# A change to a kernel

A Trainium2 kernel in raw Bass. Each change is traced through the code before it is run; then its result is given, and at the end why.

## The inputs

From the reference program:

~~~python
kernel_name = 'mk_xattn_ffn_d1_seqx_r8_fb1ef3'
~~~

The reference program's inputs, by name, type and shape:

~~~text
x: float32 [16, 128, 128]
ctx_1024: float32 [16, 128, 128]
mask_BxS2_if1: int32 [16, 128]
L0_xattn_Wq: float32 [128, 128]
L0_xattn_Wk: float32 [128, 128]
L0_xattn_Wv: float32 [128, 128]
L0_xattn_Wo: float32 [128, 128]
L0_ffn_wg: float32 [8, 128]
L0_ffn_w1: float32 [8, 256, 128]
L0_ffn_w3: float32 [8, 256, 128]
L0_ffn_w2: float32 [8, 128, 256]
~~~

## The kernel

This version passes the check below. Parts that the changes do not touch are left out, as marked.

~~~python
from contextlib import ExitStack
import numpy as np
import concourse.bass as bass
from concourse import mybir
F32 = mybir.dt.float32
F32R = mybir.dt.float32r
I32 = mybir.dt.int32
ALU = mybir.AluOpType
ACT = mybir.ActivationFunctionType
X = mybir.AxisListType.X
P = 128
B, S, D = 16, 128, 128
H, HD = 16, 8
NG, NJ = 4, 4
R = 32
QB = 4
NQ = B // QB
T = QB * S
E, I = 8, 256
NB = E * I // P
SCALE = float(HD) ** -0.5
NEG = -1.0e9 / SCALE
# ... lines 23 to 33 stand in the diff
PAIRS = 2 * B * S
IN_RANGE = "counts are at most the capacity of a region, and the table ends in a minimum with the last row or expert"
XR, GR, YR = 15, 3, 14
def split_constant(v):
    bits = np.float32(v).view(np.uint32)
    hi = np.uint32(bits & np.uint32(0xFFFFF000)).view(np.float32)
    return float(hi), float(np.float32(np.float32(v) - hi))
C_ID, C_CQ, C_CK, C_ONE, C_HEAD, C_BATCH, C_LOW, C_BIAS = 0, 128, 129, 130, 132, 148, 152, 216
C_TRI, C_ALL, C_BASE, C_FULL, C_UPTO, C_IDS, C_STEP, C_TILE = 344, 472, 600, 608, 632, 888, 888 + 2 * B, 904 + 2 * B
C_N = C_TILE + NT
C_PAD, C_END = C_N, C_N + RW
def constants():
# ... lines 46 to 59 left out
    c[:, C_ALL:C_ALL + P] = 1.0
    c[:, C_FULL:C_FULL + NC] = CT * np.arange(NC)
    for e in range(E):
        c[:, C_BASE + e] = REG * e
    for m in range(2 * E):
        c[:, C_UPTO + 2 * E * m:C_UPTO + 2 * E * m + m + 1] = 1.0
        c[:, C_STEP + m] = 0.0 if m == 2 * E - 1 else -(E - 1) * I if m == E - 1 else I
    for b in range(B):
        for k in range(2):
            c[:, C_IDS + 2 * b + k] = (k * B + b) * S + p
    c[:, C_TILE:C_TILE + NT] = np.arange(NT)
    c[:, C_PAD + D] = np.int32(PAIRS).view(np.float32)
    hi, lo = split_constant(NEG)
    for j in range(NJ):
        c[0, C_BIAS + R * j + 24] = hi
        c[0, C_BIAS + R * j + 25] = lo
# ... lines 76 to 84 stand in the diff
    order = [("V", 0), ("xT", 0)]
    for u in range(NQ):
        if u:
            order += [("V", u), ("MT", u - 1)]
        order += [("st", u, k) for k in range(2 * NG)]
        order += [("xT", u + 1)] if u + 1 < NQ else [name for tick in EARLY_FILLS for name in EARLY_FILLS[tick]]
    order += [("MT", NQ - 1)]
    for tick in range(-1, NG * (QB + 1)):
        order += last_fills(tick)
    order += END_FILLS
    slot, bank_of, turn, used = {}, {}, {}, {}
    alternate = 0
    for n, name in enumerate(order):
# ... lines 98 to 100 left out
        elif name in END_FILLS:
# ... lines 102 to 112 left out
def program(nc, x, ctx_in, mask, Wq, Wk, Wv, Wo, wg, w1, w3, w2, consts, xg, ys, out):
    slot, bank_of, turn, uses = slot_order()
    with ExitStack() as stack:
        def sb(name, shape, dt=F32):
            return stack.enter_context(nc.sbuf_tensor(name, shape, dt))
        def sem(name):
            return stack.enter_context(nc.semaphore(name))
        cst = sb("cst", [P, C_N])
        ident = cst[:, C_ID:C_ID + P]
        x_all = sb("x_all", [P, B, D])
        ctx_all = sb("ctx_all", [P, B, D])
        rows2 = sb("rows2", [P, 2, QB, 2, RW])
        shared = rows2[:, :, :, :, :].rearrange("p s b k c -> p (s b k c)")
        keep = shared[:, 0:2 * T].rearrange("p (s t) -> p s t", s=2)
        mask_i = shared[:, 2 * T:3 * T].bitcast(I32)
        xn = shared[:, 3 * T:4 * T].rearrange("p (b d) -> p b d", d=D)
        nokeep = sb("nokeep", [P, 2, T], F32R)
# ... lines 130 to 135 left out
        cum = sb("cum", [P, B + 1, E])
        which = sb("which", [P, QB, 2, E])
        place = sb("place", [P, QB, E])
        spread = sb("spread", [P, QB, 2, E])
        rows_i = sb("rows_i", [P, B, 2], I32)
        wgt = sb("wgt", [P, B, 2])
        cnt = sb("cnt", [P, E])
# ... lines 143 to 148 stand in the diff
        step = sb("step", [P, 2 * E])
        tab = sb("tab", [P, 2, NT], I32)
        pad = sb("pad", [P, E], I32)
        bias_w = sb("bias_w", [P, P], F32R)
        ones_b = sb("ones_b", [P, QB, P], F32R)
# ... lines 154 to 158 left out
        x_hi = sb("x_hi", [P, T], F32R)
        x_lo = sb("x_lo", [P, T], F32R)
        ck_hi = sb("ck_hi", [P, T], F32R)
        ck_lo = sb("ck_lo", [P, T], F32R)
        cT = sb("cT", [P, T])
        ck = sb("ck", [P, T])
        st_hi = sb("st_hi", [P, SH, T], F32R)
        st = sb("st", [P, 2, 2, NG, T], F32R)
# ... lines 167 to 178 left out
        lg = sb("lg", [P, QB, E])
# ... lines 180 to 199 left out
        x2s = [cT, ck]
# ... lines 201 to 203 left out
        line = m_hl[:, :, :].rearrange("p a m -> p (a m)")
# ... lines 205 to 236 left out
        sel_ready = sem("sel_ready")
        rows_ready, wgt_ready = sem("rows_ready"), sem("wgt_ready")
        sent = [[sem(f"sent{q}_{k}") for k in range(2)] for q in range(NQ)]
        tab_ready = sem("tab_ready")
# ... lines 241 to 247 left out
        work_full = sem("work_full")
# ... lines 249 to 299 left out
        def three_times(w):
            return w.rearrange("p k (h d) -> p (k h) d", d=HD).unsqueeze(2).to_broadcast([P, 2 * H, 3, HD])
        block = stack.enter_context(nc.Block())
        @block.sync
        def _(sp):
# ... lines 305 to 316 left out
            def block_diagonal(k, n):
# ... lines 318 to 323 left out
                for j in range(2 if k and n == 0 else NJ):
                    rows = slice(R * j, R * (j + 1))
                    sp.dma_start(bd_slot(k, n)[rows, :, j, :].bitcast(F32), st[rows, u % 2, k, :, b * S:(b + 1) * S].bitcast(F32)
                                 ).then_inc((kbd_ready if k else qbd_ready)[n % 3], 16)
            for u in range(NQ + 1):
                if u == NQ:
                    sp.wait_ge(work_full, slot["V", NQ - 1] + 1)
# ... lines 331 to 341 left out
            def fill_pads():
                sp.wait_ge(pad_ready, 1)
                sp.dma_start(xg[E * REG:E * REG + CT, :], consts[:, C_PAD:C_PAD + RW]).then_inc(padded, 16)
                _, at = nc.values_load_multi_w_load_instructions(pad[0:1, :], [mybir.EngineType.SP], min_val=0, max_val=E * REG - CT,
                                                                 skip_runtime_bounds_check_because=IN_RANGE)
# ... lines 347 to 368 stand in the diff
                sp.dma_start(xt[n % XR], xg[bass.ds(rows[n], CT), :]).then_inc(in_t[n % XR], 16)
            def results_back(count):
                for k in range(YR):
                    sp.wait_ge(ysb_out[k], 16 * ((count - 1 - k) // YR + 1))
            results_back(FIRST_TILES)
            for q in range(3):
                for k in range(2):
                    start = (k * NQ + q) * T
                    sp.dma_start(got[:, k, QB * q:QB * (q + 1), :],
                                 ys[start:start + T, :].rearrange("(b p) d -> p b d", p=P)).then_inc(in_g[q], 16)
            results_back(NT)
            for half in range(2):
                for k in range(2):
                    b = QB * (NQ - 1) + half * QB // 2
                    start = k * B * S + b * S
                    sp.dma_start(got[:, k, b:b + QB // 2, :],
                                 ys[start:start + T // 2, :].rearrange("(b p) d -> p b d", p=P)).then_inc(in_last[half], 16)
# ... lines 386 to 388 left out
            for half in range(2):
                b = half * QB // 2
                sp.wait_ge(o_ready, NQ + half)
                sp.dma_start(out_d[NQ - 1][:, b:b + QB // 2, :], o_sb[:, QB * (NQ - 1) + b:QB * (NQ - 1) + b + QB // 2, :]).then_inc(out_done, 16)
            sp.wait_ge(out_done, 16 * (NQ + 1))
# ... lines 394 to 400 stand in the diff
            col = []
            def claim(name):
                if turn[name]:
                    pe.wait_ge(into_sbuf(name), turn[name])
                return work_bank(name)
            def split_product(o, w_parts, m_parts, extra=None):
# ... lines 407 to 409 left out
                for k, (w, m) in enumerate(pairs):
                    last = nc.tensor.matmul(o, w, m, start=(k == 0), stop=(k == len(pairs) - 1))
                return last
            def transpose4(name, pieces):
                o = claim(name)
                for k, piece in enumerate(pieces):
                    last = nc.tensor.transpose(o[0:piece.shape[1], P * k:P * k + piece.shape[0]], piece,
                                               ident[0:piece.shape[0], 0:piece.shape[0]])
                last.then_inc(work_full, 1)
            pe.wait_ge(in_c, 16)
            def heads_by_query(n):
                pe.wait_ge(oT_ready, n + 1)
                for half in range(2):
                    last = nc.tensor.transpose(ob[n % 2][:, (2 + half) * P:(3 + half) * P], oT[:, n % 2, half * P:(half + 1) * P], ident)
                last.then_inc(oq_full, 1)
# ... lines 425 to 432 left out
            def fill(name):
                kind, q = name
                if kind == "x2T":
                    pe.wait_ge(xn_ready, QB * (NQ + q + 1))
                    transpose4(name, [sent_rows(q)[:, b, 0, 0:D] for b in range(QB)])
                if kind == "lg":
                    o = claim(name)
                    if q == 0:
                        pe.wait_ge(in_wg, 16)
                    taken(pe, ("x2T", q))
                    for b in range(QB):
                        last = nc.tensor.matmul(o[:, b * E:(b + 1) * E], x2s[q % 2][:, b * S:(b + 1) * S], wgT[:, :], start=True, stop=True)
                    last.then_inc(work_full, 1)
                if kind == "rk":
                    o = claim(name)
                    pe.wait_ge(sel_ready, q + 1)
                    nc.tensor.matmul(o[:, 0:QB * E], cst[:, C_TRI:C_TRI + P], sel[:, :, :].rearrange("p b e -> p (b e)"),
                                     start=True, stop=False)
                    nc.tensor.matmul(o[:, 0:QB * E], cst[:, C_ALL:C_ALL + P], cum[:, QB * q:QB * (q + 1), :].rearrange("p b e -> p (b e)"),
# ... lines 452 to 458 stand in the diff
            def transpose_maxima(u):
                pe.wait_ge(mhl_ready, u + 1)
                transpose4(("MT", u), [m_hl[:, :, :].rearrange("p a m -> p (a m)")])
            def context_values(u):
# ... lines 463 to 466 left out
                for b in range(QB):
                    last = nc.tensor.matmul(o[:, b * D:(b + 1) * D], ctxT[:, u, b * S:(b + 1) * S], wvT[:, :], start=True, stop=True)
                last.then_inc(work_full, 1)
            def front(u):
                if u >= 2:
                    heads_by_query(QB * (u - 1) - 1)
                if u == NQ:
                    transpose_maxima(u - 1)
                    for name in last_fills(-1)[:3]:
                        fill(name)
                    heads_by_dim(QB * (u - 1) - 1)
                    project_out(QB * (u - 1) - 1)
                    for name in last_fills(-1)[3:]:
                        fill(name)
# ... lines 481 to 485 left out
                for k, (is_k, g) in enumerate(stacks(u)):
# ... lines 487 to 501 left out
                    if is_k:
                        last = split_product(o[:, :], parts, (ck_hi[:, :], ck_lo[:, :]), (bias_w[:, :], nokeep[:, u % 2, :]))
                    else:
                        last = split_product(o[:, :], parts, (x_hi[:, :], x_lo[:, :]))
                    last.then_inc(work_full, 1)
            def values(n):
# ... lines 508 to 511 left out
                for half in range(2):
                    pe.wait_ge(prob_ready, NG * n + 2 * half + 2)
                    for i in range(2):
                        for j in range(NJ):
                            last = nc.tensor.matmul(ob[n % 2][R * j:R * (j + 1), half * P:(half + 1) * P],
# ... lines 517 to 519 left out
                last.then_inc(o_full, 1)
# ... lines 521 to 580 left out
            def hidden(n):
# ... lines 582 to 586 left out
                nc.tensor.matmul(both, t_lo[n % 2], first_high[:, :, bass.ds(col[n], I)], start=True, stop=False)
                nc.tensor.matmul(both, t_hi[n % 2], first_high[:, :, bass.ds(col[n], I)], start=False, stop=False)
                for k in range(2):
                    last = nc.tensor.matmul(h[:, k * I:(k + 1) * I], t_hi[n % 2], first_low[k][:, bass.ds(col[n], I)],
                                            start=False, stop=(k == 1))
                last.then_inc(h_full, 1)
            def turn_hidden(n):
# ... lines 594 to 596 left out
                for c in range(2):
                    last = nc.tensor.transpose(gb[n % 2][:, c * P:(c + 1) * P], gg[n % 2][:, c * P:(c + 1) * P], ident)
                last.then_inc(gT_full, 1)
            def down(n):
                pe.wait_ge(glo_ready, n + 1)
                if n == 0:
                    pe.wait_ge(x2_done, B)
# ... lines 604 to 606 left out
                for c in range(2):
                    w = second[:, :, bass.ds(col[n] + c * P, D)]
                    nc.tensor.matmul(o, g_hi[n % GR][:, c * P:(c + 1) * P], w, start=(c == 0), stop=False)
                    last = nc.tensor.matmul(o, g_lo[n % GR][:, c * P:(c + 1) * P], w, start=False, stop=(c == 1))
                last.then_inc(down_done, 1)
            heads_by_query(B - 1)
            col += columns(7, 11)
            heads_by_dim(B - 1)
            col += columns(11, 13)
            project_out(B - 1)
            col += columns(13, NTS[0])
# ... lines 618 to 621 left out
            for n in range(NT + 3):
                if n + 1 < NT:
                    turn_tile(n + 1)
                if n < NT:
# ... lines 626 to 628 left out
                if 1 <= n < NT + 1:
                    turn_hidden(n - 1)
                if n == 0:
                    fill(("x2T", NQ - 1))
                if n == 1:
                    fill(("lg", NQ - 1))
# ... lines 635 to 641 stand in the diff
        def _(act):
            def copy(o, i):
                return nc.scalar.activation(o, i, ACT.Copy)
            def full(name):
                act.wait_ge(work_full, slot[name] + 1)
            act.dma_start(cst[:, :], consts[:, 0:C_N]).then_inc(in_c, 16)
# ... lines 648 to 650 left out
            def clear_diagonal(k):
                act.wait_ge(in_c, 16)
                nc.scalar.activation(bd[:, k, :], cst[:, C_ID:C_ID + 1].to_broadcast([P, NG * NJ * P]), ACT.Copy, scale=0.0
# ... lines 654 to 669 left out
            def take_weights(k):
                if k == 0:
                    act.wait_ge(in_w13, 32)
                    act.wait_ge(s1_full, NG * B)
                if k == NB // 2:
                    act.wait_ge(in_w2, 16)
                    act.wait_ge(s2_full, NG * (B - 2))
                copy(wt_hi[k // 4][:, 4 * (k % 4):4 * (k % 4) + 4, :].rearrange("p k c -> p (k c)"),
                     raw[k // 4][:, 512 * (k % 4):512 * (k % 4 + 1)]).then_inc(whi_ready, 1)
            def prepare(q):
                full(("x2T", q))
                if q >= 2:
                    act.wait_ge(work_full, slot["lg", q - 2] + 1)
                    act.wait_ge(rows_ready, q - 1)
                copy(x2s[q % 2][:, :], work_bank(("x2T", q))[:, :]).then_inc(into_sbuf(("x2T", q)), 1)
# ... lines 685 to 687 left out
            def next_tokens(u, step):
# ... lines 689 to 691 left out
                if step == 3 and u < NQ:
# ... lines 693 to 697 left out
            for u in range(NQ + 1):
# ... lines 699 to 701 left out
                if u < NQ:
# ... lines 703 to 709 left out
                    for i in range(2):
                        last = copy(dst[:, :, i, :, HD * i:HD * (i + 1)], src[:, :, i, :, :])
                    last.then_inc(into_sbuf(("V", u)), 1)
                    for k, (is_k, g) in enumerate(stacks(u)):
# ... lines 714 to 724 left out
                        else:
                            i = nc.scalar.activation(st_hi[:, n % SH, :], src, ACT.Identity, bias=cst[:, C_ONE:C_ONE + 1])
# ... lines 727 to 729 left out
                for b in range(QB + 1 if u else 0):
                    for g in range(NG):
                        if b == QB and u < NQ:
                            next_tokens(u + 1, g)
                        if b >= 2 and g == 0:
                            take_heads(QB * (u - 1) + b - 2)
                        if b >= 2 and g == 2:
                            take_normalised(QB * (u - 1) + b - 2)
                        if u == NQ:
                            for name in last_fills(NG * b + g - 1):
                                if name[0] == "x2T":
                                    prepare(name[1])
                            if (b, g) == (2, 0):
                                squash(2)
                        if u == NQ - 1:
                            if (b, g) in ((1, 1), (3, 1)):
                                prepare(b // 2)
                            if (b, g) in ((2, 2), (4, 3)):
                                squash(b // 3)
                        if b < QB:
                            n = QB * (u - 1) + b
# ... lines 751 to 764 left out
            take_heads(B - 1)
            nc.scalar.activation(unused[:, :], cst[:, C_ONE:C_ONE + 1], ACT.Silu)
            take_normalised(B - 1)
# ... lines 768 to 772 left out
            def round_hidden(n):
# ... lines 774 to 776 left out
                copy(g_hi[n % GR], gb[n % 2][:, 0:I]).then_inc(ghi_ready, 1)
            round_tile(0)
            for n in range(NT + 3):
                if n + 1 < NT:
# ... lines 781 to 783 left out
                if n < NT:
# ... lines 785 to 787 left out
                    nc.scalar.activation(sil[n % 2], hb[n % 2][:, 0:I], ACT.Silu).then_inc(sil_ready, 1)
                if 1 <= n < NT + 1:
# ... lines 790 to 792 left out
        def _(pool):
            steps = [0]
            def own(ins):
                steps[0] += 1
                ins.then_inc(pool_done, 1)
                pool.wait_ge(pool_done, steps[0])
# ... lines 799 to 811 left out
            def mask_context(u):
# ... lines 813 to 816 left out
                nc.gpsimd.tensor_tensor(ck[:, :], ctxT[:, u, :], keep[:, u % 2, :], ALU.mult).then_inc(ck_ready, 1)
            def send(n, k):
                if n % QB:
                    pool.wait_ge(sent[n // QB][k], 16 * (n % QB))
                pool.indirect_dma_start(xg, bass.IndirectOffsetOnAxis(rows_i[:, n, k:k + 1], 0), sent_rows(n // QB)[:, n % QB, k, :],
                                        None, bounds_check=E * REG - CT - 1, oob_is_err=False).then_inc(sent[n // QB][k], 16)
# ... lines 823 to 830 left out
            for j in range(2, NJ):
                rows = slice(R * j, R * (j + 1))
                pool.dma_start(bd_slot(1, 0)[rows, :, j, :].bitcast(F32), st[rows, 0, 1, :, 0:S].bitcast(F32)).then_inc(first_half, 16)
            for u in range(NQ + 1):
                if u:
# ... lines 836 to 838 left out
                    for g in range(NG):
                        nc.gpsimd.tensor_tensor(m_bd[:, NJ * g:NJ * (g + 1), :], mT[:, :].unsqueeze(1).to_broadcast([P, NJ, P]),
                                                cst[:, C_HEAD + NJ * g:C_HEAD + NJ * (g + 1)].unsqueeze(2).to_broadcast([P, NJ, P]),
                                                ALU.mult).then_inc(mbd_ready, 1)
# ... lines 843 to 866 left out
        def _(dve):
# ... lines 868 to 872 left out
            def own(ins):
                dve.wait_ge(dve_done, mark(ins))
            def full(name):
                dve.wait_ge(work_full, slot[name] + 1)
# ... lines 877 to 890 left out
            def normalise_batch(n0, m, b):
                if b == 0:
# ... lines 893 to 896 left out
                    if m >= NQ:
                        nc.vector.tensor_copy(sent_rows(m - NQ)[:, :, :, D:RW].bitcast(I32),
                                              cst[:, C_IDS + 2 * n0:C_IDS + 2 * (n0 + QB)].rearrange("p (b k) -> p b k", k=2).unsqueeze(3))
                if m >= NQ:
                    nc.vector.tensor_scalar(sent_rows(m - NQ)[:, b, :, 0:D], x_all[:, n0 + b, :].unsqueeze(1).to_broadcast([P, 2, D]),
                                            mv[:, m, b, 0:1], rstd[:, m, b:b + 1], ALU.subtract, ALU.mult).then_inc(xn_ready, 1)
                    return
                nc.vector.tensor_scalar(xn[:, b, :], x_all[:, n0 + b, :], mv[:, m, b, 0:1], rstd[:, m, b:b + 1],
                                        ALU.subtract, ALU.mult).then_inc(xn_ready, 1)
# ... lines 906 to 908 left out
            def masks(u, step):
                if step == 0:
                    dve.wait_ge(in_mask[u], 16)
                    if u >= 2:
                        dve.wait_ge(work_full, slot["st", u - 2, NS - 1] + 1)
                        dve.wait_ge(ck_ready, u - 1)
                    marked[0] = mark(nc.vector.tensor_scalar(nokeep[:, u % 2, :], mask_i[:, :], 0, None, ALU.is_equal))
                else:
                    dve.wait_ge(dve_done, marked[0])
                    nc.vector.tensor_scalar(keep[:, u % 2, :], nokeep[:, u % 2, :].bitcast(F32), -1.0, 1.0, ALU.mult, ALU.add
# ... lines 919 to 922 left out
                nc.vector.memset(v[:, :, 0, :, 16:17], 1.0)
                nc.vector.memset(v[:, :, 1, :, 17:18], 1.0).then_inc(va_cleared, 1)
            clear_values(0)
            dve.wait_ge(in_x[0], 16)
            statistics(0, 0)
# ... lines 928 to 934 stand in the diff
            dve.wait_ge(ws_ready, 1)
            nc.vector.tensor_tensor(stack_columns(ws_lo), three_times(w_nat[:, 0:2, :]), stack_columns(ws_hi).bitcast(F32), ALU.subtract
                                    ).then_inc(ws_ready, 1)
            nc.vector.tensor_copy(bias_w[:, :], cst[:, C_BIAS:C_BIAS + P]).then_inc(setup_ready, 1)
            def ones_b_columns():
                nc.vector.tensor_copy(ones_b[:, :, :], cst[:, C_BATCH:C_BATCH + QB].unsqueeze(2).to_broadcast([P, QB, P])
                                      ).then_inc(setup_ready, 1)
            def context_rest(u):
                dve.wait_ge(ckhi_ready, u + 1)
                nc.vector.tensor_tensor(ck_lo[:, :], ck[:, :], ck_hi[:, :].bitcast(F32), ALU.subtract).then_inc(cklo_ready, 1)
            def take_projection(n):
                dve.wait_ge(y_full, n + 1)
                nc.vector.tensor_tensor(x_all[:, n, :], ob[n % 2][:, P:2 * P], x_all[:, n, :], ALU.add).then_inc(x2_done, 1)
            def normalise_heads(n):
# ... lines 949 to 953 left out
                nc.vector.tensor_tensor(on[:, :].rearrange("p (m i d) -> p m i d", i=2, d=HD),
                                        heads[:, :, 0:16].rearrange("p m (i d) -> p m i d", i=2),
                                        rz[:, :].rearrange("p (m i) -> p m i", i=2).unsqueeze(3).to_broadcast([P, 8, 2, HD]),
                                        ALU.mult).then_inc(on_ready, 1)
            def round_maxima():
                own(nc.vector.tensor_copy(m_hi[:, :], m_neg[:, :]))
                nc.vector.tensor_copy(m_hl[:, 0, :], m_hi[:, :].bitcast(F32))
                nc.vector.tensor_tensor(m_hl[:, 1, :], m_neg[:, :], m_hi[:, :].bitcast(F32), ALU.subtract).then_inc(mhl_ready, 1)
# ... lines 962 to 964 left out
            def routing_step(q, k):
                gt, eq = routing_scratch(q)
                other = lg[:, :, :].unsqueeze(2).to_broadcast([P, QB, E, E])
                this = lg[:, :, :].unsqueeze(3).to_broadcast([P, QB, E, E])
                lower = cst[:, C_LOW:C_LOW + E * E].rearrange("p (e f) -> p e f", e=E).unsqueeze(1).to_broadcast([P, QB, E, E])
                if k == 0:
                    full(("lg", q))
                    nc.vector.tensor_copy(lg[:, :, :].rearrange("p b e -> p (b e)"),
                                          work_bank(("lg", q))[:, 0:QB * E]).then_inc(into_sbuf(("lg", q)), 1)
                    taken(dve, ("lg", q))
                    own(nc.vector.tensor_tensor(eq, other, this, ALU.is_equal))
                    own(nc.vector.tensor_tensor(eq, eq, lower, ALU.mult))
                if k == 1:
                    own(nc.vector.tensor_tensor(gt, other, this, ALU.is_gt))
                    own(nc.vector.tensor_tensor(gt, gt, eq, ALU.add))
                    own(nc.vector.tensor_reduce(rank[:, :, :], gt, X, ALU.add))
                    own(nc.vector.tensor_scalar(sel[:, :, :], rank[:, :, :], 2.0, None, ALU.is_lt))
                if k == 2:
                    for b in range(QB):
                        ins = nc.vector.tensor_tensor(cum[:, QB * q + b + 1, :], cum[:, QB * q + b, :], sel[:, b, :], ALU.add)
                        dve.wait_ge(dve_done, mark(ins))
                    nc.vector.tensor_tensor(ew[:, :, :], sel[:, :, :], lg[:, :, :], ALU.mult).then_inc(sel_ready, 1)
                    dve.wait_ge(sel_ready, q + 1)
                    own(nc.vector.tensor_reduce(lsum[:, :], ew[:, :, :], X, ALU.add))
                    nc.vector.scalar_tensor_tensor(dif[:, :, :], lg[:, :, :], 2.0, lsum[:, :].unsqueeze(2).to_broadcast([P, QB, E]),
                                                   ALU.mult, ALU.subtract).then_inc(dif_ready, 1)
                    own(nc.vector.tensor_scalar(which[:, :, 0, :], rank[:, :, :], 0.0, None, ALU.is_equal))
                    own(nc.vector.tensor_scalar(which[:, :, 1, :], rank[:, :, :], 1.0, None, ALU.is_equal))
            def place_rows(q):
                full(("rk", q))
                ins = nc.vector.tensor_tensor(place[:, :, :], work_bank(("rk", q))[:, 0:QB * E].rearrange("p (b e) -> p b e", e=E),
                                              cst[:, C_BASE:C_BASE + E].unsqueeze(1).to_broadcast([P, QB, E]), ALU.add)
                ins.then_inc(into_sbuf(("rk", q)), 1)
                taken(dve, ("rk", q))
                own(nc.vector.tensor_tensor(spread[:, :, :, :], place[:, :, :].unsqueeze(2).to_broadcast([P, QB, 2, E]), which[:, :, :, :],
                                            ALU.mult))
                own(nc.vector.tensor_reduce(line[:, 0:2 * QB].rearrange("p (b k) -> p b k", k=2), spread[:, :, :, :], X, ALU.add))
                nc.vector.tensor_copy(rows_i[:, QB * q:QB * (q + 1), :].rearrange("p b k -> p (b k)"), line[:, 0:2 * QB]).then_inc(rows_ready, 1)
                dve.wait_ge(rows_ready, q + 1)
            def weigh(q):
                dve.wait_ge(th_ready, q + 1)
                own(nc.vector.tensor_scalar(ew[:, :, :], th[:, :, :], 0.5, 0.5, ALU.mult, ALU.add))
                own(nc.vector.tensor_tensor(spread[:, :, :, :], ew[:, :, :].unsqueeze(2).to_broadcast([P, QB, 2, E]), which[:, :, :, :],
                                            ALU.mult))
                own(nc.vector.tensor_reduce(wgt[:, QB * q:QB * (q + 1), :], spread[:, :, :, :], X, ALU.add))
            upto = cst[:, C_UPTO:C_UPTO + 4 * E * E].rearrange("p (m f) -> p m f", f=2 * E)
            base = cst[:, C_BASE:C_BASE + E]
            def counts(f):
# ... lines 1013 to 1036 stand in the diff
                    own(nc.vector.tensor_reduce(expert, passed, X, ALU.add))
                    own(nc.vector.tensor_reduce(first, skipped, X, ALU.add))
                if part == 2:
                    own(nc.vector.tensor_scalar(tab[:, 1, 0:n], expert, float(E - 1), float(I), ALU.min, ALU.mult))
                    own(nc.vector.tensor_tensor(first, number, first, ALU.subtract))
# ... lines 1042 to 1054 stand in the diff
                number = cst[:, C_TILE:C_TILE + n]
                groups = group[:, :, :].rearrange("p k e -> p (k e)")
                below = x2s[1][:, 0:4 * E * E].rearrange("p (m f) -> p m f", f=2 * E)
# ... lines 1058 to 1066 stand in the diff
                if part == 1:
                    own(nc.vector.scalar_tensor_tensor(origin[:, :], ended[:, :], -float(CT), origin[:, :], ALU.mult, ALU.add))
                    own(nc.vector.tensor_tensor(step[:, :], origin[:, 1:2 * E + 1], origin[:, 0:2 * E], ALU.subtract))
                    own(nc.vector.tensor_tensor(passed, ended[:, 1:2 * E + 1].unsqueeze(1).to_broadcast([P, n, 2 * E]),
                                                number.unsqueeze(2).to_broadcast([P, n, 2 * E]), ALU.is_le))
                    own(nc.vector.tensor_tensor(moved, passed, step[:, :].unsqueeze(1).to_broadcast([P, n, 2 * E]), ALU.mult))
                    own(nc.vector.tensor_reduce(spot, moved, X, ALU.add))
                if part == 2:
                    own(nc.vector.tensor_tensor(moved, passed, cst[:, C_STEP:C_STEP + 2 * E].unsqueeze(1).to_broadcast([P, n, 2 * E]), ALU.mult))
                    own(nc.vector.tensor_reduce(column, moved, X, ALU.add))
                    own(nc.vector.tensor_copy(tab[:, 1, NTS[0]:NT], column))
                    own(nc.vector.scalar_tensor_tensor(spot, number, float(CT), spot, ALU.mult, ALU.add))
                    nc.vector.tensor_scalar(tab[:, 0, NTS[0]:NT], spot, origin[:, 0:1], float(E * REG), ALU.add, ALU.min).then_inc(tab_ready, 1)
            def rest_of_weights(k):
                dve.wait_ge(whi_ready, k + 1)
                if k == NB // 2:
                    dve.wait_ge(s2_full, NG * (B - 1))
                piece = slice(4 * (k % 4), 4 * (k % 4) + 4)
                nc.vector.tensor_tensor(wt_lo[k // 4][:, piece, :].rearrange("p k c -> p (k c)"), raw[k // 4][:, 512 * (k % 4):512 * (k % 4 + 1)],
                                        wt_hi[k // 4][:, piece, :].rearrange("p k c -> p (k c)").bitcast(F32),
                                        ALU.subtract).then_inc(wlo_ready, 1)
            def split_tokens(u):
                full(("xT", u))
                dve.wait_ge(xhi_ready, u + 1)
                nc.vector.tensor_tensor(x_lo[:, :], work_bank(("xT", u))[:, :], x_hi[:, :].bitcast(F32),
                                        ALU.subtract).then_inc(into_sbuf(("xT", u)), 1)
# ... lines 1093 to 1095 left out
            for u in range(NQ + 1):
# ... lines 1097 to 1107 left out
                if u < NQ:
# ... lines 1109 to 1116 left out
                    for k, (is_k, g) in enumerate(stacks(u)):
# ... lines 1118 to 1122 left out
                        nc.vector.scalar_tensor_tensor(
                            st[:, u % 2, is_k, g, :], st_hi[:, n % SH, :].bitcast(F32),
                            cst[:, (C_CK if is_k else C_CQ):(C_CK if is_k else C_CQ) + 1],
                            work_bank(("st", u, k))[:, :], ALU.mult, ALU.add).then_inc(into_sbuf(("st", u, k)), 1)
                if u == 0:
                    clear_values(1)
                for b in range(QB + 1):
                    for g in range(NG):
# ... lines 1131 to 1148 left out
                        if u + 1 == NQ:
                            tick = NG * b + g
# ... lines 1151 to 1154 left out
                        if u >= 1 and b >= 2 and g == 3:
                            take_projection(QB * (u - 1) + b - 2)
                        if u == NQ:
                            tick = NG * b + g
                            for k in WEIGHT_STEPS.get(tick, []):
# ... lines 1160 to 1175 stand in the diff
                            dve.wait_ge(s1_full, k + 1)
                            nc.vector.tensor_reduce(m_neg[:, H * (b - 1) + NJ * g:H * (b - 1) + NJ * (g + 1)],
                                                    s1[k % s1_ring(u)][:, :].rearrange("p (j q) -> p j q", j=NJ), X, ALU.max,
                                                    negate=True).then_inc(max_done, 1)
                        if u + 1 == NQ:
                            if tick == 5:
                                second_statistics(1)
                            if tick in (7, 8, 9):
                                routing_step(0, tick - 7)
                            if tick == 10:
                                normalise(QB, NQ + 1)
                            if tick == 11:
                                place_rows(0)
                            if tick == 12:
                                weigh(0)
                            if tick in (15, 16, 17):
                                routing_step(1, tick - 15)
# ... lines 1193 to 1195 left out
            def rest_of_tile(n):
                dve.wait_ge(thi_ready, n + 1)
                nc.vector.tensor_tensor(t_lo[n % 2], tb[n % 2], t_hi[n % 2].bitcast(F32), ALU.subtract).then_inc(tlo_ready, 1)
            def rest_of_hidden(n):
                dve.wait_ge(ghi_ready, n + 1)
                nc.vector.tensor_tensor(g_lo[n % GR], gb[n % 2][:, 0:I], g_hi[n % GR].bitcast(F32), ALU.subtract).then_inc(glo_ready, 1)
            def take_rows(n):
# ... lines 1203 to 1205 left out
                nc.vector.tensor_reduce(y_sb[n % YR], yb[:, 0:2 * D].rearrange("p (k d) -> p d k", k=2), X, ALU.add).then_inc(ysb_ready, 1)
            def gather(b):
# ... lines 1208 to 1212 left out
                own(nc.vector.scalar_tensor_tensor(acc[b % 2], got[:, 0, b, :], wgt[:, b, 0:1], x_all[:, b, :], ALU.mult, ALU.add))
                ins = nc.vector.scalar_tensor_tensor(o_sb[:, b, :], got[:, 1, b, :], wgt[:, b, 1:2], acc[b % 2], ALU.mult, ALU.add)
                if b % QB == QB - 1 or b == QB * (NQ - 1) + 1:
                    ins.then_inc(o_ready, 1)
            normalise_heads(B - 1)
            take_projection(B - 1)
            second_statistics(NQ - 1)
            rest_of_tile(0)
            for n in range(NT + 3):
                if n + 1 < NT:
# ... lines 1223 to 1225 left out
                if n < NT:
# ... lines 1227 to 1229 left out
                    nc.vector.tensor_tensor(gg[n % 2], sil[n % 2], hb[n % 2][:, I:2 * I], ALU.mult).then_inc(gg_ready, 1)
# ... lines 1231 to 1271 left out
~~~

## The check

Each version is built for the chip and then run in the instruction-level simulator with its race detector on. The run must end, and the outputs must be finite and agree with the reference within bounds. A version can fail by a data race, a semaphore race, a deadlock, NaN or inf, wrong values, a read of memory that it has not written, or a refusal by the build. The simulator fills memory that was never written with NaN and refuses most reads of bytes that still belong to an earlier tile.

## Change 1, to the kernel above

~~~diff
--- before.py
+++ after.py
@@ -23,11 +23,11 @@
 EPS = 1e-5
 SH = 3
 CT = 128
-ROUTED = 2 * (NQ - 1) * T
-FULL_TILES = (ROUTED - E * (CT - 1) + CT - 1) // CT
-FIRST_TILES = (ROUTED - E) // CT + E
+FULL_TILES = [(2 * q * T - E * (CT - 1) + CT - 1) // CT for q in (2, 3)]
+FIRST_TILES = (2 * (NQ - 1) * T - E) // CT + E
 NT = (2 * B * S - E) // CT + E
-NTS = (FULL_TILES, NT - FULL_TILES)
+BEGIN = (0, FULL_TILES[0], FULL_TILES[1], NT)
+NTS = (FULL_TILES[1], NT - FULL_TILES[1])
 NC = B * S // CT
 REG = B * S + CT
 RW = D + 1
@@ -76,9 +76,9 @@
     return c
 WORK_BANKS, STACK_BANKS = (6, 7), (0, 1, 6, 7)
 EARLY_FILLS = {4: [("x2T", 0)], 6: [("lg", 0)], 10: [("rk", 0)], 12: [("x2T", 1)], 14: [("lg", 1)], 18: [("rk", 1)]}
-LAST_FILLS = {2: [("x2T", 2)], 4: [("lg", 2)], 7: [("rk", 2)], 8: [("cn", 0)]}
+LAST_FILLS = {0: [("cn", 0)], 4: [("x2T", 2)], 6: [("lg", 2)], 9: [("rk", 2)], 10: [("cn", 1)]}
 WEIGHT_STEPS = {0: [0, 1], 2: [2, 3], 3: [4], 4: [5], 8: [6], 9: [7], 12: [8], 14: [9], 16: [10], 17: [11]}
-END_FILLS = [("x2T", NQ - 1), ("lg", NQ - 1), ("rk", NQ - 1), ("cn", 1)]
+END_FILLS = [("x2T", NQ - 1), ("lg", NQ - 1), ("rk", NQ - 1), ("cn", 2)]
 def last_fills(tick):
     return LAST_FILLS.get(tick, [])
 def slot_order():
@@ -143,6 +143,7 @@
         tiles = sb("tiles", [P, E])
         until = sb("until", [P, E])
         begun = sb("begun", [P, E])
+        moved_on = sb("moved_on", [P, E])
         group = sb("group", [P, 2, E])
         origin = sb("origin", [P, 2 * E + 1])
         ended = sb("ended", [P, 2 * E + 1])
@@ -347,22 +348,22 @@
                 for row in at:
                     sp.dma_start(xg[bass.ds(row, CT), :], consts[:, C_PAD:C_PAD + RW]).then_inc(padded, 16)
             def open_phase(f):
-                if f:
+                if f == 2:
                     fill_pads()
                 sp.wait_ge(tab_ready, f + 1)
-                _, at = nc.values_load_multi_w_load_instructions(tab[0:1, 0, NTS[0] * f:NTS[0] * f + NTS[f]], [mybir.EngineType.SP],
+                _, at = nc.values_load_multi_w_load_instructions(tab[0:1, 0, BEGIN[f]:BEGIN[f + 1]], [mybir.EngineType.SP],
                                                                  min_val=0, max_val=E * REG, skip_runtime_bounds_check_because=IN_RANGE)
-                for q in (range(3) if f == 0 else range(3, NQ)):
+                for q in ((0, 1), (2,), (3,))[f]:
                     for k in range(2):
                         sp.wait_ge(sent[q][k], 16 * QB)
-                if f:
+                if f == 2:
                     sp.wait_ge(padded, 16 * (E + 1))
                 return list(at)
             rows = open_phase(0)
             sp.wait_ge(o_full, 3 * QB)
             for n in range(NT):
-                if n == NTS[0]:
-                    rows += open_phase(1)
+                if n in BEGIN[1:3]:
+                    rows += open_phase(BEGIN.index(n))
                 if n >= XR:
                     sp.wait_ge(t_full, n - XR + 1)
                     sp.wait_ge(ysb_out[(n - XR) % YR], 16 * ((n - XR) // YR + 1))
@@ -394,7 +395,7 @@
         @block.tensor
         def _(pe):
             def columns(first, last):
-                pe.wait_ge(tab_ready, 1 if first < NTS[0] else 2)
+                pe.wait_ge(tab_ready, 1 if last <= BEGIN[1] else 2 if last <= BEGIN[2] else 3)
                 _, at = nc.values_load_multi_w_load_instructions(tab[0:1, 1, first:last], [mybir.EngineType.PE],
                                                                  min_val=0, max_val=(E - 1) * I, skip_runtime_bounds_check_because=IN_RANGE)
                 return list(at)
@@ -452,7 +453,8 @@
                                      start=False, stop=True).then_inc(work_full, 1)
                 if kind == "cn":
                     o = claim(name)
-                    nc.tensor.matmul(o[:, 0:E], cst[:, C_ALL:C_ALL + P], cum[:, QB * 3 if q == 0 else B, :], start=True, stop=True).then_inc(work_full, 1)
+                    pe.wait_ge(sel_ready, q + 2)
+                    nc.tensor.matmul(o[:, 0:E], cst[:, C_ALL:C_ALL + P], cum[:, (2 * QB, 3 * QB, B)[q], :], start=True, stop=True).then_inc(work_full, 1)
             def transpose_tokens(u):
                 pe.wait_ge(xn_ready, QB * (u + 1))
                 transpose4(("xT", u), [xn[:, b, :] for b in range(QB)])
@@ -635,7 +637,7 @@
                 if n == 4:
                     fill(("rk", NQ - 1))
                 if n == 5:
-                    fill(("cn", 1))
+                    fill(("cn", 2))
                 if 11 <= n < NTS[0]:
                     col += columns(NTS[0] + 4 * (n - 11), min(NTS[0] + 4 * (n - 10), NT))
         @block.scalar
@@ -928,7 +930,7 @@
             masks(0, 0)
             masks(0, 1)
             normalise(0, 0)
-            nc.vector.memset(origin[:, 2 * E:2 * E + 1], float(E * REG))
+            nc.vector.memset(origin[:, :], float(E * REG))
             nc.vector.memset(ended[:, 0:1], 0.0)
             nc.vector.memset(cum[:, 0, :], 0.0).then_inc(setup_ready, 1)
             dve.wait_ge(in_w, 32)
@@ -1013,24 +1015,29 @@
                 full(("cn", f))
                 nc.vector.tensor_copy(cnt[:, :], work_bank(("cn", f))[:, 0:E]).then_inc(into_sbuf(("cn", f)), 1)
                 taken(dve, ("cn", f))
-            def tiles_of(out_tiles, first, last, compare):
+            def tiles_of(out_tiles, first, last, compare, scratch):
                 c = last - first
-                need = x2s[0][:, 0:E * c].rearrange("p (e f) -> p e f", e=E)
+                need = scratch[:, 0:E * c].rearrange("p (e f) -> p e f", e=E)
                 own(nc.vector.tensor_tensor(need, cnt[:, :].unsqueeze(2).to_broadcast([P, E, c]),
                                             cst[:, C_FULL + first:C_FULL + last].unsqueeze(1).to_broadcast([P, E, c]), compare))
                 own(nc.vector.tensor_reduce(out_tiles, need, X, ALU.add))
-            def full_tiles(part):
-                n = NTS[0]
+            def taken_tiles(out_taken, before, room, available):
+                own(nc.vector.tensor_scalar(out_taken, before, -1.0, float(room), ALU.mult, ALU.add))
+                own(nc.vector.scalar_tensor_tensor(out_taken, out_taken, 0.0, available, ALU.max, ALU.min))
+            def sums_of_tiles(scratch):
+                below = scratch[:, 0:E * E].rearrange("p (e f) -> p e f", e=E)
+                own(nc.vector.tensor_tensor(below, tiles[:, :].unsqueeze(1).to_broadcast([P, E, E]), upto[:, 0:E, 0:E], ALU.mult))
+                own(nc.vector.tensor_reduce(until[:, :], below, X, ALU.add))
+            def half_tiles(part):
+                n = BEGIN[1]
                 number = cst[:, C_TILE:C_TILE + n]
-                below = x2s[0][:, 0:E * E].rearrange("p (e f) -> p e f", e=E)
-                passed, skipped = (x2s[0][:, k * n * E:(k + 1) * n * E].rearrange("p (n e) -> p n e", e=E) for k in range(2))
+                passed, skipped = (x2s[1][:, k * n * E:(k + 1) * n * E].rearrange("p (n e) -> p n e", e=E) for k in range(2))
                 expert, first, spot = (line[:, k * n:(k + 1) * n] for k in range(3))
                 if part == 0:
                     counts(0)
-                    tiles_of(tiles[:, :], 1, 3 * T // CT + 1, ALU.is_ge)
-                    own(nc.vector.tensor_tensor(below, tiles[:, :].unsqueeze(1).to_broadcast([P, E, E]), upto[:, 0:E, 0:E], ALU.mult))
-                    own(nc.vector.tensor_reduce(until[:, :], below, X, ALU.add))
                 if part == 1:
+                    tiles_of(tiles[:, :], 1, 2 * T // CT + 1, ALU.is_ge, x2s[1])
+                    sums_of_tiles(x2s[1])
                     own(nc.vector.tensor_tensor(passed, until[:, :].unsqueeze(1).to_broadcast([P, n, E]),
                                                 number.unsqueeze(2).to_broadcast([P, n, E]), ALU.is_le))
                     own(nc.vector.tensor_tensor(skipped, passed, tiles[:, :].unsqueeze(1).to_broadcast([P, n, E]), ALU.mult))
@@ -1042,13 +1049,40 @@
                     own(nc.vector.tensor_scalar(expert, expert, float(REG), None, ALU.mult))
                     own(nc.vector.scalar_tensor_tensor(spot, first, float(CT), expert, ALU.mult, ALU.add))
                     nc.vector.tensor_scalar(tab[:, 0, 0:n], spot, float(E * REG), None, ALU.min).then_inc(tab_ready, 1)
+                    own(nc.vector.tensor_tensor(until[:, :], until[:, :], tiles[:, :], ALU.subtract))
+                    taken_tiles(moved_on[:, :], until[:, :], n, tiles[:, :])
+            def full_tiles(part):
+                n = BEGIN[2] - BEGIN[1]
+                number = cst[:, C_TILE:C_TILE + n]
+                passed, moved = (x2s[0][:, k * n * E:(k + 1) * n * E].rearrange("p (n e) -> p n e", e=E) for k in range(2))
+                expert, spot = (line[:, k * n:(k + 1) * n] for k in range(2))
+                if part == 0:
+                    counts(1)
+                    tiles_of(tiles[:, :], 1, 3 * T // CT + 1, ALU.is_ge, x2s[0])
+                    own(nc.vector.tensor_tensor(tiles[:, :], tiles[:, :], moved_on[:, :], ALU.subtract))
+                    sums_of_tiles(x2s[0])
+                    own(nc.vector.tensor_tensor(passed, until[:, :].unsqueeze(1).to_broadcast([P, n, E]),
+                                                number.unsqueeze(2).to_broadcast([P, n, E]), ALU.is_le))
+                    own(nc.vector.tensor_tensor(until[:, :], until[:, :], tiles[:, :], ALU.subtract))
+                if part == 1:
+                    own(nc.vector.scalar_tensor_tensor(origin[:, 0:E], until[:, :], -float(CT), base, ALU.mult, ALU.add))
+                    own(nc.vector.scalar_tensor_tensor(origin[:, 0:E], moved_on[:, :], float(CT), origin[:, 0:E], ALU.mult, ALU.add))
+                    own(nc.vector.tensor_tensor(step[:, 0:E], origin[:, 1:E + 1], origin[:, 0:E], ALU.subtract))
+                    own(nc.vector.tensor_tensor(moved, passed, step[:, 0:E].unsqueeze(1).to_broadcast([P, n, E]), ALU.mult))
+                    own(nc.vector.tensor_reduce(spot, moved, X, ALU.add))
+                    own(nc.vector.tensor_reduce(expert, passed, X, ALU.add))
+                if part == 2:
+                    own(nc.vector.tensor_scalar(tab[:, 1, BEGIN[1]:BEGIN[2]], expert, float(E - 1), float(I), ALU.min, ALU.mult))
+                    own(nc.vector.scalar_tensor_tensor(spot, number, float(CT), spot, ALU.mult, ALU.add))
+                    nc.vector.tensor_scalar(tab[:, 0, BEGIN[1]:BEGIN[2]], spot, origin[:, 0:1], float(E * REG), ALU.add, ALU.min
+                                            ).then_inc(tab_ready, 1)
+                    dve.wait_ge(tab_ready, 2)
                 if part == 3:
-                    own(nc.vector.tensor_tensor(until[:, :], until[:, :], tiles[:, :], ALU.subtract))
-                    own(nc.vector.tensor_scalar(until[:, :], until[:, :], -1.0, float(n), ALU.mult, ALU.add))
-                    own(nc.vector.scalar_tensor_tensor(tiles[:, :], until[:, :], 0.0, tiles[:, :], ALU.max, ALU.min))
-                    tiles_of(begun[:, :], 0, 3 * T // CT, ALU.is_gt)
-                    own(nc.vector.tensor_tensor(group[:, 0, :], begun[:, :], tiles[:, :], ALU.subtract))
-                    own(nc.vector.scalar_tensor_tensor(origin[:, 0:E], tiles[:, :], float(CT), base, ALU.mult, ALU.add))
+                    taken_tiles(until[:, :], until[:, :], n, tiles[:, :])
+                    own(nc.vector.tensor_tensor(moved_on[:, :], moved_on[:, :], until[:, :], ALU.add))
+                    tiles_of(begun[:, :], 0, 3 * T // CT, ALU.is_gt, x2s[0])
+                    own(nc.vector.tensor_tensor(group[:, 0, :], begun[:, :], moved_on[:, :], ALU.subtract))
+                    own(nc.vector.scalar_tensor_tensor(origin[:, 0:E], moved_on[:, :], float(CT), base, ALU.mult, ALU.add))
                     own(nc.vector.scalar_tensor_tensor(origin[:, E:2 * E], begun[:, :], float(CT), base, ALU.mult, ALU.add))
             def other_tiles(part):
                 n = NTS[1]
@@ -1058,9 +1092,9 @@
                 passed, moved = (x2s[k][:, 0:n * 2 * E].rearrange("p (n m) -> p n m", m=2 * E) for k in range(2))
                 spot, column = (line[:, k * n:(k + 1) * n] for k in range(2))
                 if part == 0:
-                    counts(1)
+                    counts(2)
                     nc.vector.tensor_tensor(pad[:, :], cnt[:, :], base, ALU.add).then_inc(pad_ready, 1)
-                    tiles_of(tiles[:, :], 0, NC, ALU.is_gt)
+                    tiles_of(tiles[:, :], 0, NC, ALU.is_gt, x2s[0])
                     own(nc.vector.tensor_tensor(group[:, 1, :], tiles[:, :], begun[:, :], ALU.subtract))
                     own(nc.vector.tensor_tensor(below, groups.unsqueeze(1).to_broadcast([P, 2 * E, 2 * E]), upto, ALU.mult))
                     own(nc.vector.tensor_reduce(ended[:, 1:2 * E + 1], below, X, ALU.add))
@@ -1160,16 +1194,19 @@
                                 rest_of_weights(k)
                             if tick == 1:
                                 normalise(2 * QB, NQ + 2)
+                                half_tiles(0)
                                 weigh(1)
-                            if tick in (5, 6, 7):
-                                routing_step(2, tick - 5)
-                            if tick == 8:
+                            if tick in (3, 4):
+                                half_tiles(tick - 2)
+                            if tick in (7, 8, 9):
+                                routing_step(2, tick - 7)
+                            if tick == 10:
                                 place_rows(2)
-                            if tick in (9, 10, 11):
-                                full_tiles(tick - 9)
-                            if tick == 12:
+                            if tick in (12, 14, 15):
+                                full_tiles((12, 14, 15).index(tick))
+                            if tick == 16:
                                 weigh(2)
-                            if tick == 15:
+                            if tick == 18:
                                 full_tiles(3)
                         if u < NQ and b >= 1:
                             k = NG * (QB * u + b - 1) + g
~~~

### Trace

1. The hunks, in order.
- Constants: `FULL_TILES` becomes a list, `BEGIN` is new, and `FIRST_TILES`, `NTS` are reformed.
- Fills: `LAST_FILLS` is now cn0 at tick 0, x2T2 at 4, lg2 at 6, rk2 at 9, cn1 at 10. `END_FILLS` ends in `("cn", 2)`.
- New SBUF `moved_on` [P, 8].
- SP: three phases in `open_phase`, on `tab_ready` 1, 2, 3.
- PE: `columns` picks one of three `tab_ready` values. The `cn` fill waits on `sel_ready` and reads `cum` row 8, 12 or 16. The tail fills cn 2.
- DVE setup: the memset covers all of `origin`.
- DVE: `tiles_of` takes a scratch; `taken_tiles`, `sums_of_tiles`, `half_tiles` are new; `full_tiles` is rewritten; `other_tiles` uses `counts(2)`.
- DVE ticks at u = 4: `half_tiles` at 1, 3, 4; `routing_step(2, ·)` moves from 5, 6, 7 to 7, 8, 9; `place_rows(2)` from 8 to 10; `full_tiles` to 12, 14, 15, 18; `weigh(2)` to 16.

2. Numbers. For q=2, (2048-1016+127)//128 = 9. For q=3, (3072-1016+127)//128 = 17. `NT` = 4088//128+8 = 39 and `FIRST_TILES` = 3064//128+8 = 31. So `BEGIN` = (0, 9, 17, 39) and `NTS` = (17, 22). With eight remainders of at most 127, two groups give at least ceil(1032/128) = 9 full tiles and three give at least 17. The first two phase sizes are therefore guaranteed to be filled.

3. Is `cum` complete when the early `cn` reads it? cn 0 waits `sel_ready` 2 and reads row 8, which `routing_step(1, 2)` writes with a completion wait before its `sel_ready` increment. cn 1 waits 3 for row 12, cn 2 waits 4 for row 16. Ordered.

4. `line` aliases `m_hl`, and `half_tiles(1)` writes it at tick 3. Could PE still be transposing the last maxima? `counts(0)` waited for `full(("cn", 0))`. In the slot order cn 0 comes after MT 3, and the Trainium skill, "TensorE: Matmul & The Clock Gate", says that matmuls complete in program order. The read is over.

5. `x2s[1]` as scratch at tick 3. Its last reader on PE is lg 1, and `routing_step(1, 0)` waited for that. Its next writer is `prepare(3)`, behind x2T 3, which waits `xn_ready` for a normalisation later on DVE. Width: 2*9*8 = 144 and 8*8 = 64 columns, inside 512. `x2s[0]` in `full_tiles` needs at most 12*8 = 96 or 2*8*8 = 128 columns and follows `place_rows(2)`. Both fit.

6. Values. `half_tiles` leaves `moved_on` = min(max(9 - before, 0), tiles). `full_tiles` subtracts it from the floor counts, builds starts as base + 128*moved_on - 128*before, and part 3 adds the second take. `step[:, 0:E]` reads `origin[:, 8]`; that column holds E*REG from the memset, so a passed last expert lands at E*REG minus its offset. `C_FULL` 1..8 covers 1024 tokens and 1..12 covers 1536. No wrong origin appears. Growth in SBUF is 32 bytes per partition.

7. SP and PE. At n = 9 and 17, `BEGIN.index(n)` gives 1 and 2, awaiting `tab_ready` 2 and 3. `columns(7, 11)` has last = 11, so it waits for 2, and `columns(13, 17)` also waits for 2. `columns(17, 21)` waits for 3 at n = 11; cn 2 is filled at n = 5. The padding goes with phase 2 only, along with its wait. These close.

8. Now the moved routing against ACT, which the diff does not touch. ACT at u = 4 runs `if (b, g) == (2, 0): squash(2)`, tick 8. Its body is left out, but it is the step between `dif` and `th`: `routing_step(q, 2)` increments `dif_ready`, and `weigh(q)` waits `th_ready`. It must need `dif_ready` 3. For group 0, routing runs at 7, 8, 9 and squash at (2, 2) = 10; for group 1, routing at 15, 16, 17 and squash at (4, 3) = 19. For group 2 the old order was routing 5, 6, 7 and squash 8. Now routing ends at DVE tick 9 while squash stays at ACT tick 8.

9. Is that mere lateness, or a cycle? It is a cycle if DVE needs ACT's post-squash work before finishing tick 9. DVE at u = 4 runs `for k in WEIGHT_STEPS.get(tick, [])` ahead of its routing step. Tick 8 has k = 6 and tick 9 has k = 7. `rest_of_weights(6)` begins `dve.wait_ge(whi_ready, 7)` and `rest_of_weights(7)` waits for 8. Only ACT's `take_weights(k)` supplies those, one increment each.

10. Where does ACT call `take_weights(6)` and `take_weights(7)`? The call is not printed; lines 751 to 764 come after the squash in the same tick's body. If it follows the same `WEIGHT_STEPS` ticks, ACT at tick 8 is in `squash(2)`, waiting for `dif_ready` 3, with `whi_ready` at 6 (k = 0..5 done). DVE at tick 8 waits for `whi_ready` 7 and never reaches `routing_step(2, 1)`. Even one tick ahead, k = 7 would come in ACT's tick 8 body after the squash, and DVE's tick 9 wait for 8 would block before `routing_step(2, 2)`.

11. Could ACT be further ahead? Its own wait at k = 8, `s2_full` NG*14, places k = 8 no earlier than the scores of batch 13, and the table's gap between tick 4 and tick 8 matches the former routing ticks 5, 6, 7. That fits a shared schedule. Only a call issuing both k = 6 and k = 7 before ACT's tick 8 squash would break the cycle.

12. PE cannot break it, since no PE instruction increments `dif_ready` or `whi_ready`. Other blocking at ACT's tick 8 is also possible: the exponentials after the squash feed PE, and DVE's head work depends on PE.

13. Weighing. Arithmetic, aliasing, slots and spaces close. The one unclosed place is the squash left at tick 8 against `dif_ready` at DVE tick 9, with `whi_ready` between them. On in-order queues this stops on every schedule if the hidden weight calls follow the shared table. The forecast is a deadlock around tick 8 of the last pass, with the unseen ACT lines as the reservation.

Verdict before the run: it deadlocks (chance of passing: 20 in 100).

### Result

The version deadlocked.

~~~text
DeadlockException: Deadlock detected!
simulate(): machine quiescent with 13 timeline(s) still parked — deadlock:
  Core 0: DVE waits for ACT, ACT waits for DVE.
  Core 0: DVE is stuck at I-5564 (TensorTensor, kernel.py:1119): whi_ready (Sem215) is 6 and must be >= 7. ACT I-4054 (Activation, kernel.py:646) would add 1, but comes 3 instructions after I-4050, where ACT is stuck; 5 more instructions would add to it.
  Core 0: ACT is stuck at I-4050 (Activation, kernel.py:689): dif_ready (Sem217) is 2 and must be >= 3. DVE I-5592 (TensorScalarPtr, kernel.py:991) would add 1, but comes 16 instructions after I-5564, where DVE is stuck; 1 more instruction would add to it.
  Core 0: SP is stuck at I-433 (TensorLoad, kernel.py:354): 
~~~

## Trying a fix

Steps 8 to 10 found it: ACT I-4050 waits for `dif_ready` 3, DVE I-5564 for `whi_ready` 7. `squash(2)` must follow `routing_step(2, 2)`, moved to tick 9. (3, 0) is tick 12, before `weigh(2)` at 16. The SP line is cut.

~~~diff
--- before.py
+++ after.py
@@ -742,5 +742,5 @@
                                 if name[0] == "x2T":
                                     prepare(name[1])
-                            if (b, g) == (2, 0):
+                            if (b, g) == (3, 0):
                                 squash(2)
                         if u == NQ - 1:
~~~

ACT now issues the weight copies of ticks 8 and 9 before the squash, so `whi_ready` can reach 8 and DVE can finish tick 9, which supplies `dif_ready` 3. `weigh(2)` at tick 16 still comes after the squash. No count or space changes. The remaining risk is the `rk` fill at tick 9, which waits for `sel_ready` 3 of the same DVE tick, beside unprinted head work; the new table arithmetic has also not yet run to the end. Chance of passing: 80 in 100.

The patched version passed the check.

The run confirms that the build passes with `squash(2)` at (3, 0), and that the new tables hold for the drawn inputs; it was not run on a chip. The patch cures the fault. It gives up any overlap of the squash with ticks 10 and 11: (2, 2), tick 10, as group 0 uses, also follows routing, but was not run. Both the forecast's and the try's placing of the weight copies in ACT's ticks rest on left-out calls.

## Why change 1 failed

The deciding rule comes from the code and the message: two in-order streams each wait for a later increment of the other. The Trainium skill's page on debugging hangs names unsatisfiable semaphore waits as a cause, so a chip would hang too (not run).

In the passing kernel, routing ran at ticks 5, 6, 7, and `WEIGHT_STEPS` has no entry between ticks 4 and 8.

The trace in hindsight. The forecast was right. Steps 8 to 10 decided it. Step 6 is false in "lands at E*REG minus its offset": the steps telescope to `origin[:, 8]` - `origin[:, 0]`, then 128*number and `origin[:, 0]` are added, which gives E*REG + 128*number, and the result is clamped to E*REG.

Steps 8, 10 and 11 rested on left-out lines: the body of `squash` and ACT's calls to `take_weights`. The message settles what `squash(2)` waits for and that the seventh `whi_ready` comes after it. The five further increments match k = 7 to 11 in `WEIGHT_STEPS`. Step 12's other blocking, through PE, is not what the message reports. The patched version passed, so no second fault showed.

To carry over. When a step is moved to later ticks in one engine's hand-made schedule, find its consumer on the other engine. Check that no wait the producer now meets before its increment depends, directly or through another engine, on something the consumer's engine does only after the consumer's wait.
